# A change to a kernel

A Trainium2 kernel in raw Bass. Each change is traced through the code before it is run; then its result is given, and at the end why.

## The inputs

From the reference program:

~~~python
kernel_name = 'mk_gnn_resnorm_d4_gnn_r8_927f0b'
~~~

The reference program's inputs, by name, type and shape:

~~~text
x: float32 [12500, 64]
src: int32 [200000]
dst: int32 [200000]
edge_attr_64: float32 [200000, 64]
L0_gnn_W: float32 [64, 256]
L0_gnn_att_src: float32 [4, 64]
L0_gnn_att_dst: float32 [4, 64]
L0_gnn_bias: float32 [256]
L0_gnn_Wl: float32 [256, 64]
L0_gnn_bl: float32 [64]
L2_gnn_We_w: float32 [64, 64]
L2_gnn_We_b: float32 [64]
L2_gnn_eps: float32 [1, 1]
L2_gnn_W1: float32 [64, 128]
L2_gnn_b1: float32 [128]
L2_gnn_W2: float32 [128, 64]
L2_gnn_b2: float32 [64]
L3_gnn_Wl1: float32 [128, 64]
L3_gnn_bl1: float32 [128]
L3_gnn_Wr1: float32 [128, 64]
L3_gnn_Wl2: float32 [32, 128]
L3_gnn_bl2: float32 [32]
L3_gnn_Wr2: float32 [32, 128]
L3_gnn_Wl3: float32 [128, 32]
L3_gnn_bl3: float32 [128]
L3_gnn_Wr3: float32 [128, 32]
L3_gnn_Wl4: float32 [64, 128]
L3_gnn_bl4: float32 [64]
L3_gnn_Wr4: float32 [64, 128]
~~~

## The kernel

This version passes the check below. Parts that the changes do not touch are left out, as marked.

~~~python
import math
from contextlib import ExitStack
import concourse.bass as bass
from concourse import mybir
F32 = mybir.dt.float32
BF16 = mybir.dt.bfloat16
F16 = mybir.dt.float16
I16 = mybir.dt.int16
I32 = mybir.dt.int32
ALU = mybir.AluOpType
ACT = mybir.ActivationFunctionType
X_AXIS = mybir.AxisListType.X
P = 128
N_NODES = 12500
N_EDGES = 200000
D = 64
H = 4
HID = 128
LAT = 32
TILES = -(-N_NODES // P)
TAIL = N_NODES - (TILES - 1) * P
NPAD = TILES * P
C = 4
GE = P * C
SLOTS = 8
ROUNDS = -(-N_EDGES // (GE * SLOTS))
GROUPS = ROUNDS * SLOTS
FULL_GROUPS = N_EDGES // GE
EDGE_TAIL_P = (N_EDGES - FULL_GROUPS * GE) // C
TB = 7
BLOCKS = TILES // TB
HALF = TB * P // 2
NEG_SLOPE = 0.2
SCORE_RANGE = 16.0
FAR = -3e38
LN_EPS = 1e-5
GATW = H * D + H + 1
GAT_ROW = D + H
PAIRS = BLOCKS // 2
KT = 49
STEPS = KT // TB
CHUNK = 8
CHUNKS = KT * P // CHUNK
PER_TILE = P // CHUNK
WIDE_ROW = TILES * CHUNK
COLS = GROUPS * C
ROUND_COLS = SLOTS * C
TURN_SHARE = (1 << 16) // TB + 1
PIECES = [14, 14, 14, 7] * 2
PIECE_AT = [sum(PIECES[:j]) for j in range(len(PIECES))]
SRC_HALF = TILES // 2
UNIT = (TILES + 1) * LAT
assert STEPS * TB == KT and 2 * STEPS == BLOCKS and sum(PIECES) == TILES and WIDE_ROW % 2 == 0
assert PAIRS * 2 * TB == TILES and SLOTS % 4 == 0 and SLOTS & (SLOTS - 1) == 0 and (N_EDGES - FULL_GROUPS * GE) % C == 0
class Chain:
    def __init__(self, eng, sem):
        self.eng, self.sem, self.base, self.it, self.per, self.n = eng, sem, 0, 0, 0, 0
    def loop(self, it, per):
        if self.per == 0:
            self.base += self.n
        self.it, self.per, self.n = it, per, 0
    def __call__(self, ins):
        self.n += 1
        ins.then_inc(self.sem, 1)
        self.eng.wait_ge(self.sem, (self.base + self.n) if self.per == 0 else self.it * self.per + (self.base + self.n))
    def start(self, it, per):
        self.base, self.it, self.per, self.n = per, it, per, 0
    def close(self, trips):
        assert self.n == self.per, (self.n, self.per)
        self.base += trips * self.per
        self.it, self.per, self.n = 0, 0, 0
def build(nc, x, edge_attr, src_r, dst_r, dst_b, src_c, dst_c, w, out):
    ctx = ExitStack()
    with ctx:
        def sb(name, shape, dt=F32):
            return ctx.enter_context(nc.sbuf_tensor(name, shape, dt))
        def sem(name):
            return ctx.enter_context(nc.semaphore(name))
# ... lines 79 to 87 left out
        slots_free = {parts: sem(f"slots_free_{parts}") for parts in (1, 3)}
        gathered = {parts: [sem(f"gathered_{parts}_{s}") for s in range(SLOTS)] for parts in (1, 3)}
        for ps in passes:
            dt = F32 if ps["parts"] == 1 else BF16
            ps["table"] = nc.dram_tensor(f"table_{ps['name']}", (NPAD, ps["row"]), dt, kind="Internal").ap()
# ... lines 93 to 97 left out
            else:
                ps["nodes"] = nc.dram_tensor(f"nodes_{ps['name']}", (P, TILES * ps["row"]), BF16, kind="Internal").ap()
        counts = nc.dram_tensor("counts", (KT, P, TILES * P), BF16, kind="Internal").ap()
        ranges = nc.dram_tensor("ranges", (P, TB * 2), I32, kind="Internal").ap()
        STORING = ["gat", "gine", "sage1", "sage2", "sage3"]
# ... lines 103 to 105 left out
        step_sem = {key: sem(key) for key in step_users}
        def block_count(key, name, b):
            return b + (step_users[key].index(name) * BLOCKS + 1)
        tables_before, xp_before, stored = [], [], PAIRS
        for k, ps in enumerate(passes):
# ... lines 111 to 126 left out
        idx_loaded = [sem(f"idx_loaded_{s}") for s in range(SLOTS)]
# ... lines 128 to 150 left out
        X = sb("X", [P, TILES, D])
        ARENA = sb("ARENA", [P, 33602])
        taken = [0]
        def arena(cols, shape=None, dt=F32, at=None):
            if at is None:
                at, taken[0] = taken[0], taken[0] + cols
            assert at + cols <= 33602
            ap = ARENA[:, at:at + cols]
            return ap if dt is F32 else ap.bitcast(dt)
        ACC = arena(TILES * GATW)
        DEG = sb("DEG", [P, TILES])
        RDEG = sb("RDEG", [P, TILES])
        DST = sb("DST", [P, (GROUPS + 1) * C])
        NODE = sb("NODE", [P, TILES])
        TBASE = sb("TBASE", [P, TILES])
        COL = sb("COL", [P, P])
        BEHIND = sb("BEHIND", [P, 1])
        IDENT = sb("IDENT", [P, P])
        ZEROS = sb("ZEROS", [P, GATW], BF16)
        ZERO = ZEROS[:, 0:P]
        SPAN = sb("SPAN", [P, GROUPS + 1, 2], I32)
        SCHED = sb("SCHED", [P, BLOCKS + 2], I32)
        idx = sb("idx", [P, SLOTS, C], I32)
# ... lines 174 to 179 left out
        ONE = sb("ONE", [P, 1])
# ... lines 181 to 185 left out
        VALS = arena(TILES * 3 * H, dt=BF16).rearrange("p (t q k) -> p t q k", t=TILES, q=3)
        ASRC = arena(TILES * 2 * H).rearrange("p (t k) -> p t k", t=TILES)
        WSELF = arena(TILES * H).rearrange("p (t h) -> p t h", t=TILES)
        XP_AT, RING_AT, SLOTS_AT, INDEX_AT = 4 * UNIT, 4 * UNIT + 9408, 4 * UNIT + 9408 + 6272, 4 * UNIT + 9408 + 6272 + 4096
        XP_flat = arena(9408, dt=BF16, at=XP_AT)
        RING = arena(6272, dt=BF16, at=RING_AT).rearrange("p (b v) -> p b v", b=TILES)
        SRC16 = arena((COLS + ROUND_COLS) // 2, dt=I16, at=INDEX_AT)
        taken[0] = 0
        STAGE = arena(TILES * P, dt=BF16)
        MARKS = arena(8 * 512, dt=BF16)
# ... lines 196 to 198 left out
        KEY, AKEY = KEY_pad[:, 0:COLS], AKEY_pad[:, 0:COLS]
        BASES = arena(CHUNKS)
        RANGES = arena(P * TB * 2, dt=I32)
        dst_raw, src_raw, src_rows = arena(COLS, dt=I32), arena(COLS, dt=I32), arena(COLS, dt=I32)
        ends = arena(2 * COLS).rearrange("p (a j) -> p a j", a=2)
        FIRSTS, UPTO = arena(TB), arena(TB)
# ... lines 205 to 209 left out
        DSUM = sb("DSUM", [P, 2, 2 * D])
        MOST = sb("MOST", [P, 2])
        FLAG = sb("FLAG", [P, 1])
        HOTS = sb("HOTS", [P, 2])
        HOTS_I = sb("HOTS_I", [P, 2], I32)
        LASTS = sb("LASTS", [P, BLOCKS])
        TARGETS = sb("TARGETS", [P, STEPS + 1])
        INFO = sb("INFO", [P, 2], I32)
        GAINS = sb("GAINS", [P, STEPS], I32)
        rangev = sb("rangev", [P, 2 * H])
        WIDE = sb("WIDE", [P, 1], I32)
# ... lines 221 to 223 left out
        for k, ps in enumerate(passes):
# ... lines 225 to 244 left out
        def early(rows, cols):
            at = used[0]
            used[0] += cols
            return ACC[0:rows, at:at + cols]
        TOP = early(P, TILES * H).rearrange("p (t h) -> p t h", t=TILES)
# ... lines 250 to 252 left out
        W = early(D, H * D)
# ... lines 254 to 256 left out
        BD = early(P, 2 * P).rearrange("p (a k) -> p a k", a=2)
# ... lines 258 to 265 left out
        MST = sb("MST", [P, 2, D])
        CV = sb("CV", [P, D])
# ... lines 268 to 271 left out
        W2 = sb("W2", [P, D])
        b2 = sb("b2", [P, D])
        S1, S2 = sb("S1", [P, HID]), sb("S2", [HID, 2 * LAT])
        S3, S4 = sb("S3", [2 * LAT, HID]), sb("S4", [HID, 2 * D])
        sb1, sb2 = sb("sb1", [P, 1]), sb("sb2", [P, LAT])
        sb3, sb4 = sb("sb3", [P, 1]), sb("sb4", [P, D])
        hid = bigT[:, TB * P:2 * TB * P]
        def psum(name, cols):
            return ctx.enter_context(nc.psum_tensor(name, [P, cols], F32))
        ps_turn = psum("ps_turn", 2048)
        ps_hid = ps_turn[:, 0:1024]
        ps_dense = [ps_turn[:, 1024:1536], ps_turn[:, 1536:2048]]
        ps_out = psum("ps_out", 1024)
        ps_pair = psum("ps_pair", 1024)
        ps_agg = ps_pair[:, 0:512]
        ps_sums = [ps_out[:, 0:512], ps_agg[:, :], ps_out[:, 512:1024]]
        ps_exp_all = ps_pair[:, 512:1024]
        ps_gat = ps_exp_all[:, 64:64 + TB * D]
        ps_exp = ps_exp_all[:, 0:C * 2 * H].rearrange("p (c k) -> p c k", c=C)
        def units(lo, cols):
            return ARENA[:, lo * UNIT:lo * UNIT + (TILES + 1) * cols].rearrange("p (t k) -> p t k", k=cols)
        acc_of = [ACC[:, :].rearrange("p (t k) -> p t k", k=GATW)] + [
            units({"dev": 0, "gine": 0, "sage1": 0, "sage2": 3, "sage3": 1, "sage4": 0}[ps["name"]], ps["n"]) for ps in passes[1:]]
        Q2, Z, Q4 = units(2, LAT), units(0, LAT), units(2, D)
        const_loads = [
# ... lines 297 to 319 left out
        N_CONST = 16 * len(const_loads)
        block = ctx.enter_context(nc.Block())
        def upper_halves(ap):
            dims = ["a", "b", "c", "d"][:len(ap.shape) - 1]
            lead = " ".join(dims[:-1] + [""]) if len(dims) > 1 else ""
            last = dims[-1]
            axes = f"p {lead}"
            return ap.bitcast(BF16).rearrange(f"{axes}({last} two) -> {axes}{last} two", two=2)[(slice(None),) * len(ap.shape) + (1,)]
        def parts_of(n):
            return big[:, 0:n], big[:, TB * 2 * D:TB * 2 * D + n], tmp_flat[:, 2 * TB * D:2 * TB * D + n]
        def wide(eng):
            return eng.value_load(WIDE[0:1, 0:1], min_val=0, max_val=1)
        def settle(eng):
            eng.sem_inc(waits_passed, 1)
        def load_span(eng, regs, g):
            eng.reg_load(regs, SPAN[0:1, bass.ds(g, 1), :].rearrange("p a b -> p (a b)"))
        def load_spans(eng, spans, s, g):
            if s % 4 == 0:
                for q in range(2):
                    eng.reg_mov(spans[5][q], spans[3][q])
                eng.reg_load([reg for pair in spans[0:5] for reg in pair], SPAN[0:1, bass.ds(g, 5), :].rearrange("p a b -> p (a b)"))
        def this_span(eng, spans, s):
            return span(eng, spans[s % 4])
        def next_span(eng, spans, s):
            return span(eng, spans[s % 4 + 1])
        def last_span(eng, spans, s):
            return span(eng, spans[s % 4 - 1 if s % 4 else 5])
        def span(eng, regs):
            return (eng.snap(regs[0], min_val=0, max_val=TILES - 1), eng.snap(regs[1], min_val=1, max_val=TILES))
        def pieces_before(k, j):
            halves = len(PIECES) // 2
            return sum({"dev": 2 * KT if j < halves else 0}.get(p["name"], KT) for p in passes[1:k] if p["parts"] == 3)
        def units_before(k):
            return sum((4 if p["name"] == "dev" else 2) * KT for p in passes[1:k] if p["parts"] == 3)
        def pieces_of(k, half):
            both = range(len(PIECES))
            if passes[k]["name"] == "dev":
                return both[2 * half:2 * half + 2]
            return both[half * len(PIECES) // 2:(half + 1) * len(PIECES) // 2]
        def load_four(eng, spans, s, g):
            if s % 4 == 0:
                eng.reg_load([reg for pair in spans[0:4] for reg in pair], SPAN[0:1, bass.ds(g, 4), :].rearrange("p a b -> p (a b)"))
            return span(eng, spans[s % 4])
        def turn_registers(eng, name):
            return [eng.alloc_register(f"{name}_{q}") for q in ("turn_gain", "turn_share", "turn_base", "turn_first", "turn_upto")]
        def begin_turns(eng, turns):
            eng.reg_mov(turns[4], 0)
        def begin_step(eng, turns, b):
            gain, share, base, _, upto = turns
            eng.reg_load([gain], GAINS[0:1, bass.ds(b, 1)])
            eng.reg_mov(share, 0)
            eng.reg_mov(base, upto)
        def cold_rounds(eng, turns, r0, cold_round):
            gain, share, base, first, upto = turns
            eng.reg_mov(first, upto)
            eng.reg_add(share, share, gain)
            eng.reg_alu(upto, share, 16, ALU.arith_shift_right)
            eng.reg_add(upto, upto, base)
            first, upto = eng.snap(first, min_val=0, max_val=ROUNDS), eng.snap(upto, min_val=0, max_val=ROUNDS)
            with eng.If(first < upto):
                with eng.Fori(first, upto) as l:
                    cold_round(nc.s_assert_within(l + r0, 0, ROUNDS - 1, skip_runtime_bounds_check_because="upto <= ROUNDS - r0"))
# ... lines 382 to 397 left out
        def late_half(eng, b, late):
            with eng.If(b > 0):
                late(nc.s_assert_within(b - 1, 0, BLOCKS - 1, skip_runtime_bounds_check_because="b > 0"))
        @block.sync
        def _(sp):
            for dst, src in const_loads:
                sp.dma_start(dst, src).then_inc(loaded, 16)
            def feed(k):
                ps = passes[k]
                order = full_order[k]
                def load_dst(s, g):
                    sp.wait_ge(dstb_free, g + 1)
                    sp.dma_start(dstb[:, s % 2, :], dst_b[bass.ds(g, 1), :].rearrange("a e -> (a e)").partition_broadcast(P)).then_inc(dstb_loaded[s % 2], 16)
                def one(i, s, edges):
                    g = i * SLOTS + s
                    sp.wait_ge(ps["slots_free"], g + (order * GROUPS + 1))
                    sp.dma_start(idx[:, s, :], src_r[:, bass.ds(g * C, C)]).then_inc(idx_loaded[s], 16)
                    if ps["name"] == "gat":
                        load_dst(s + 1, g + 1)
                    if ps["name"] == "gine":
                        if not edges:
                            sp.sem_inc(edges_loaded[s], 16)
                        else:
                            sp.dma_start(ps["buf"][0:edges, s, :, D:2 * D],
                                         edge_attr[bass.ds(g * GE, edges * C), :].rearrange("(p c) d -> p c d", c=C)).then_inc(edges_loaded[s], 16)
                if ps["name"] == "gat":
                    load_dst(0, 0)
                if ps["name"] != "gine":
                    with sp.Fori(0, ROUNDS) as i:
                        for s in range(SLOTS):
                            one(i, s, P)
                else:
                    with sp.Fori(0, ROUNDS - 1) as i:
                        for s in range(SLOTS):
                            one(i, s, P)
                    for s in range(SLOTS):
                        g = (ROUNDS - 1) * SLOTS + s
                        one(ROUNDS - 1, s, P if g < FULL_GROUPS else EDGE_TAIL_P if g == FULL_GROUPS else 0)
            def build_sync(sp):
                sp.wait_ge(arena_open, 1)
                sp.dma_start(dst_raw, dst_c).then_inc(raw_loaded, 16)
                sp.dma_start(src_raw, src_c).then_inc(raw_loaded, 16)
                sp.dma_start(src_rows, src_r).then_inc(raw_loaded, 16)
                sp.wait_ge(ranges_in, 1)
                sp.dma_start(ranges, range_ends_i.rearrange("p m a -> p (m a)")).then_inc(ranges_stored, 16)
# ... lines 443 to 456 left out
            def load_piece(j, t, before):
                sp.wait_ge(piece_used[j], t + (before + 1))
                settle(sp)
                return lambda at: sp.dma_start(RING[:, PIECE_AT[j]:PIECE_AT[j] + PIECES[j], :],
                                               counts[bass.ds(t, 1), :, at * P:(at + PIECES[j]) * P].rearrange("a p (b v) -> p (a b) v", b=PIECES[j])
                                               ).then_inc(piece_loaded[j], 16)
# ... lines 463 to 480 left out
                def load_nodes(e, c):
                    sp.wait_ge(table_done, e * (16 * per) + 16 * (before + per))
                    settle(sp)
                    sp.dma_start(XP_flat[:, bass.ds(c * (TB * row), TB * row)], ps["nodes"][:, bass.ds(c * (TB * row), TB * row)]).then_inc(xp_loaded, 16)
# ... lines 485 to 501 left out
            with sp.If(wide(sp) > 0):
                with sp.Fori(0, GROUPS) as g:
                    sp.wait_ge(max_free, g + 1)
                    sp.dma_start(idx[:, 0, :], src_r[:, bass.ds(g * C, C)]).then_inc(max_loaded, 16)
                    sp.dma_start(dstb[:, 0, :], dst_b[bass.ds(g, 1), :].rearrange("a e -> (a e)").partition_broadcast(P)).then_inc(max_loaded, 16)
            feed(0)
# ... lines 508 to 514 left out
        def _(pool):
            pool.iota(COL[:, :], [[1, P]], base=0, channel_multiplier=0, allow_small_or_imprecise_dtypes=True).then_inc(consts_ready, 1)
            pool.iota(TBASE[:, :], [[P, TILES]], base=0, channel_multiplier=0, allow_small_or_imprecise_dtypes=True).then_inc(consts_ready, 1)
            pool.iota(NODE[:, :], [[P, TILES]], base=0, channel_multiplier=1, allow_small_or_imprecise_dtypes=True).then_inc(consts_ready, 1)
            pool.iota(BEHIND[:, :], [[1, 1]], base=TB, channel_multiplier=TB, allow_small_or_imprecise_dtypes=True).then_inc(consts_ready, 1)
            pool.memset(IDENT[:, :], 0.0).then_inc(consts_ready, 1)
            pool.wait_ge(consts_ready, 5)
            pool.affine_select(out=IDENT[:, :], in_=IDENT[:, :], compare_op=ALU.not_equal, fill=1.0, base=0,
                               pattern=[[-1, P]], channel_multiplier=1).then_inc(consts_ready, 1)
            pool.wait_ge(span_in, 1)
            pool.iota(big[:, 0:GROUPS], [[1, GROUPS]], base=0, channel_multiplier=0, allow_small_or_imprecise_dtypes=True).then_inc(group_numbers, 1)
            pool.partition_all_reduce(extreme[:, :, :].rearrange("p a g -> p (a g)"), extreme[:, :, :].rearrange("p a g -> p (a g)"),
                                      P, bass.bass_isa.ReduceOp.max).then_inc(span_red, 1)
# ... lines 528 to 531 left out
            with pool.If(wide(pool) > 0):
                with pool.Fori(0, GROUPS) as g:
                    pool.wait_ge(max_loaded, g * 32 + 32)
                    settle(pool)
                    for c in range(C):
                        pool.indirect_dma_start(passes[0]["buf"][:, 0, c, :], None, passes[0]["table"][:, :],
                                                bass.IndirectOffsetOnAxis(idx[:, 0, c:c + 1], 0)).then_inc(max_gathered, 16)
            def gather(ps, s):
                for c in range(C):
                    pool.indirect_dma_start(ps["buf"][:, s, c, 0:ps["row"]], None, ps["table"][:, :],
                                            bass.IndirectOffsetOnAxis(idx[:, s, c:c + 1], 0)).then_inc(ps["gathered"][s], 16)
            def gather_all(k):
                ps, order = passes[k], full_order[k]
                pool.wait_ge(table_done, 16 * tables_before[k])
                with pool.Fori(0, ROUNDS) as i:
                    for s in range(SLOTS):
                        pool.wait_ge(ps["slots_free"], i * SLOTS + (order * GROUPS + s + 1))
                        pool.wait_ge(idx_loaded[s], i * 16 + (order * ROUNDS * 16 + 16))
                        settle(pool)
                        gather(ps, s)
            def gather_cold(k):
                ps = passes[k]
                pool.wait_ge(table_done, 16 * tables_before[k])
                with pool.Fori(0, pool.value_load(INFO[0:1, 1:2], min_val=1, max_val=ROUNDS)) as i:
                    for s in range(SLOTS):
                        pool.reg_add(taken_slots, taken_slots, 1)
                        pool.wait_ge(ps["slots_free"], pool.snap(taken_slots, min_val=1, max_val=8 * GROUPS))
                        settle(pool)
                        gather(ps, s)
                pool.reg_add(taken_slots, taken_slots, SLOTS - 1)
            def build_pool():
                pool.wait_ge(arena_open, 1)
                pool.iota(spare[0], [[1, COLS]], base=0, channel_multiplier=0, allow_small_or_imprecise_dtypes=True).then_inc(build_numbers, 1)
                pool.iota(iota_f, [[1, WIDE_ROW]], base=0, channel_multiplier=0, allow_small_or_imprecise_dtypes=True).then_inc(build_numbers, 1)
                pool.iota(BASES, [[WIDE_ROW, CHUNKS]], base=0, channel_multiplier=0, allow_small_or_imprecise_dtypes=True).then_inc(build_numbers, 1)
                pool.iota(FIRSTS, [[CHUNK, TB]], base=0, channel_multiplier=CHUNK * TB, allow_small_or_imprecise_dtypes=True).then_inc(build_numbers, 1)
                pool.wait_ge(ends_in, 1)
                pool.partition_all_reduce(ends.rearrange("p a j -> p (a j)"), ends.rearrange("p a j -> p (a j)"),
                                          P, bass.bass_isa.ReduceOp.max).then_inc(ends_red, 1)
                pool.wait_ge(most_in, 1)
                pool.partition_all_reduce(MOST[:, :], MOST[:, :], P, bass.bass_isa.ReduceOp.max).then_inc(most_red, 1)
# ... lines 573 to 582 left out
        def node_tensor(pe, k, b):
            ps = passes[k]
            if ps["name"] in ("dev", "sage2", "sage4"):
                return
            pe.wait_ge(step_sem["stack_ready"], block_count("stack_ready", ps["name"], b))
            settle(pe)
            if ps["name"] == "gat":
                for j in range(2 * TB):
                    last = pe.transpose(ps_turn[:, j * P:(j + 1) * P], big[:, j * P:(j + 1) * P], IDENT[:, :])
                last.then_inc(step_sem["turned"], 1)
                return
            kdim = 2 * LAT if ps["name"] == "sage3" else 2 * D
            for j in range(TB):
                last = pe.transpose(ps_turn[0:kdim, j * P:(j + 1) * P], big[:, j * kdim:(j + 1) * kdim], IDENT[:, :])
            last.then_inc(step_sem["turned"], 1)
            wa = {"gine": W1S, "sage1": S1, "sage3": S3}[ps["name"]]
            wb = {"gine": W2, "sage1": S2, "sage3": S4}[ps["name"]]
            m = {"gine": D, "sage1": 2 * LAT, "sage3": 2 * D}[ps["name"]]
            pe.wait_ge(step_sem["copied"], block_count("copied", ps["name"], b))
            for q in range(2):
                last = pe.matmul(ps_hid[:, 512 * q:512 * q + HALF], wa[:, :], bigT[0:kdim, q * HALF:(q + 1) * HALF], start=True, stop=True)
            last.then_inc(step_sem["hidden"], 1)
            pe.wait_ge(step_sem["relued"], block_count("relued", ps["name"], b))
            for j in range(TB):
                last = pe.matmul(ps_out[:, j * m:(j + 1) * m], hid[:, j * P:(j + 1) * P], wb[:, :], start=True, stop=True)
            last.then_inc(step_sem["product"], 1)
        def gat_product(pe, b):
            pe.wait_ge(step_sem["copied"], block_count("copied", "gat", b))
            settle(pe)
            pe.wait_ge(product_read, b + 1)
            settle(pe)
            for j in range(TB):
                for q in range(2):
                    last = pe.matmul(ps_gat[:, j * D:(j + 1) * D], bigT[:, (2 * j + q) * P:(2 * j + q + 1) * P], MST[:, q, :],
                                     start=(q == 0), stop=(q == 1))
            last.then_inc(step_sem["product"], 1)
        @block.tensor
        def _(pe):
# ... lines 621 to 640 left out
            pe.wait_ge(prep_done, 3)
            pe.matmul(ps_agg[:, 0:P], biasb[:, 0, :], IDENT[:, :], start=True, stop=True).then_inc(prep_t, 1)
            with pe.Fori(0, PAIRS) as b:
                pe.wait_ge(score_in, b + 1)
                settle(pe)
                for q in range(2):
                    for j in range(TB):
                        last = pe.transpose(ps_turn[0:D, q * 1024 + j * P:q * 1024 + (j + 1) * P],
                                            big[:, (q * TB + j) * D:(q * TB + j + 1) * D], IDENT[:, :])
                    last.then_inc(score_t, 1)
                for q in range(2):
                    pe.wait_ge(score_c, b * 2 + (q + 1))
                    for j in range(q * TB, (q + 1) * TB):
                        last = pe.matmul(ps_out[:, j * 2 * H:(j + 1) * 2 * H], bigT[0:D, j * P:(j + 1) * P], Wa[:, :], start=True, stop=True)
                last.then_inc(score_mm, 1)
            def pass_tensor(k):
                ps = passes[k]
                gat = ps["name"] == "gat"
                n, parts, buf = ps["n"], ps["parts"], ps["buf"]
                hots = [onehot[0], onehot[1], onehot_rest] if parts == 1 else [onehot_h[0], onehot_h[1], onehot_rest_h]
                def aggregate(hot, s, done):
                    sums = ps_sums[hot]
                    if gat:
                        upper = upper_halves([*(onehots[:, q, :] for q in range(2)), onehot_rest_flat][hot])
                        for c in range(C):
                            for q in range(3):
                                pe.matmul(sums[:, H * D:H * D + (H if q else H + 1)], upper[:, c * P:(c + 1) * P],
                                          upper_halves(wparts[:, s % 2, c, q, 0:H if q else H + 1]),
# ... lines 669 to 679 left out
                def further_tile(prev):
                    pe.reg_add(rest, rest, 1)
                    count = pe.snap(rest, min_val=1, max_val=GROUPS * TILES)
                    pe.wait_ge(ps["rest_hot"], count)
                    settle(pe)
                    pe.wait_ge(ps["rest_acc"], count)
                    settle(pe)
                    aggregate(2, prev, ps["rest_agg"])
                def second_tile(prev, lo, hi):
                    with pe.If(lo + 1 < hi):
                        further_tile(prev)
                def further_tiles(prev, lo, hi):
                    with pe.If(lo + 2 < hi):
                        with pe.Fori(lo + 2, hi) as t:
                            further_tile(prev)
                def expand(g, lo, hi):
                    pe.wait_ge(logit_ready, g + 1)
                    pe.matmul(ps_exp_all[:, 0:C * 2 * H], ZERO[:, :], ZERO[:, 0:C * 2 * H], start=True, stop=False)
                    with pe.Fori(lo, hi) as t:
                        pe.reg_add(spread, spread, 1)
                        pe.wait_ge(nodehot_ready, pe.snap(spread, min_val=1, max_val=GROUPS * TILES))
                        for c in range(C):
                            for q in range(3):
                                last = pe.matmul(ps_exp[:, c, :], nodehot[:, c * P:(c + 1) * P],
                                                 VALS[:, bass.ds(t, 1), q, :].rearrange("p a k -> p (a k)"),
                                                 start=False, stop=False)
                        last.then_inc(expand_done, 1)
                    pe.matmul(ps_exp_all[:, 0:C * 2 * H], ZERO[:, :], ZERO[:, 0:C * 2 * H],
                              start=False, stop=True).then_inc(expand_open, 1)
                def one_round(i):
                    for s in range(SLOTS):
                        g = i * SLOTS + s
                        load_spans(pe, spans, s, g)
                        last = (s - 1) % SLOTS, *last_span(pe, spans, s)
                        second_tile(*last)
                        if gat:
                            expand(g + 1, *next_span(pe, spans, s))
                        further_tiles(*last)
                        if gat:
                            pe.wait_ge(messages_ready, g * 2 + 2)
                            settle(pe)
                            pe.wait_ge(ps["first_hot"], g + 2)
                        else:
                            pe.wait_ge(ps["gathered"][s], i * (16 * C) + (full_order[k] * ROUNDS + 1) * 16 * C)
                        settle(pe)
                        if ps["name"] == "gine":
                            pe.wait_ge(edges_loaded[s], i * 16 + 16)
                            settle(pe)
                        if not gat:
                            pe.wait_ge(ps["first_hot"], g + 1)
                            settle(pe)
                            pe.wait_ge(ps["first_acc"], g + 1)
# ... lines 732 to 734 left out
                    pe.reg_mov(reg, value)
                pe.wait_ge(pass_open, full_order[k] + 1)
                if gat:
                    pe.reg_mov(spread, 0)
                    pe.sem_inc(expand_done, 1)
                    load_span(pe, spans[0], 0)
                    expand(0, *span(pe, spans[0]))
                pe.matmul(ps_agg[:, 0:n], ZERO[:, :], ZEROS[:, 0:n], start=True, stop=True).then_inc(ps["first_agg"], 1)
                def dense(b, late=None):
                    if late:
                        late()
                    node_tensor(pe, k, b)
                def finish():
                    second_tile(SLOTS - 1, *span(pe, spans[3]))
                    further_tiles(SLOTS - 1, *span(pe, spans[3]))
                sweep(pe, one_round, finish, dense,
                      (lambda b: gat_product(pe, b)) if gat else None)
            def build_tensor():
                half, more = pe.alloc_register("pe_half"), pe.alloc_register("pe_more")
                bounds = [pe.alloc_register(f"pe_bound{q}") for q in range(8)]
                pe.reg_mov(half, 0)
                pe.reg_mov(more, 0)
                pe.wait_ge(ranges_loaded, 16)
                def count(c, marks, opens, closes):
                    for q in range(2):
                        at = (c % 2) * 1024 + q * 512
                        last = pe.matmul(ps_turn[:, at:at + WIDE_ROW // 2], marks[:, 0:P], marks[:, P + q * (WIDE_ROW // 2):P + (q + 1) * (WIDE_ROW // 2)],
                                         start=opens, stop=closes)
                    return last
                with pe.Fori(0, CHUNKS // 4) as i:
                    pe.reg_load(bounds, RANGES[0:1, bass.ds(i * 8, 8)])
                    for c in range(4):
# ... lines 767 to 783 left out
                        settle(pe)
                        count(c, MARKS[:, at + 1024:at + 2048], False, True).then_inc(chunk_done, 1)
            seen, turn, bank = pe.alloc_register("pe_pair"), pe.alloc_register("pe_turn"), pe.alloc_register("pe_bank")
            arrived = pe.alloc_register("pe_arrived")
            turns = turn_registers(pe, "pe")
            def dense_unit(k, t, u, srcs):
                ps = passes[k]
                n = 3 * ps["n"]
                XP = XP_flat[:, 0:srcs * n].rearrange("p (b w) -> p b w", b=srcs)
# ... lines 793 to 803 left out
            def pass_dense(k):
                ps = passes[k]
                n, buf, row = ps["n"], ps["buf"], ps["row"]
                dev = ps["name"] == "dev"
                def cold_round(r):
                    pe.reg_add(arrived, arrived, 16 * C)
                    for s in range(SLOTS):
                        lo, hi = load_four(pe, spans, s, r * SLOTS + s)
                        pe.wait_ge(ps["gathered"][s], pe.snap(arrived, min_val=1, max_val=len(passes) * ROUNDS * 16 * C))
                        settle(pe)
                        with pe.Fori(lo, hi) as t:
                            pe.reg_add(seen, seen, 1)
                            count = pe.snap(seen, min_val=1, max_val=len(passes) * GROUPS * TILES)
                            pe.wait_ge(pair_hot, count)
                            settle(pe)
                            pe.wait_ge(pair_acc, count)
                            settle(pe)
                            hot = onehot_ring[:, bass.ds(pe.snap(turn, min_val=0, max_val=1024), GE)]
                            sums = ps_pair[:, bass.ds(pe.snap(bank, min_val=0, max_val=512), n)]
                            for c in range(C):
                                for q in range(3):
                                    last = pe.matmul(sums, hot[:, c * P:(c + 1) * P], buf[:, s, c, q * n:(q + 1) * n],
                                                     start=(c == 0 and q == 0), stop=(c == C - 1 and q == 2))
                            last.then_inc(pair_agg, 1)
                            pe.reg_alu(turn, turn, 1024, ALU.bitwise_xor)
                            pe.reg_alu(bank, bank, 512, ALU.bitwise_xor)
# ... lines 830 to 875 left out
        def _(act):
# ... lines 877 to 897 left out
            def node_scalar(k, b, blk):
                ps = passes[k]
                name = ps["name"]
                if name in ("gine", "sage1", "sage3"):
                    kdim = 2 * LAT if name == "sage3" else 2 * D
                    bias = {"gine": b1, "sage1": sb1, "sage3": sb3}[name]
                    act.wait_ge(step_sem["turned"], block_count("turned", ps["name"], b))
                    act.activation(bigT[0:kdim, 0:TB * P], ps_turn[0:kdim, 0:TB * P], ACT.Copy).then_inc(step_sem["copied"], 1)
                    act.wait_ge(step_sem["hidden"], block_count("hidden", ps["name"], b))
                    act.activation(hid.rearrange("p (q n) -> p q n", q=2),
                                   ps_hid.rearrange("p (q n) -> p q n", q=2)[:, :, 0:HALF], ACT.Relu,
                                   bias=bias[:, :]).then_inc(step_sem["relued"], 1)
                if name == "dev":
                    act.wait_ge(dev_in, b + 1)
                    act.activation(tmp[:, 1, 0:TB * D], tmp[:, 1, 0:TB * D], ACT.Sqrt).then_inc(dev_out, 1)
                if name in ("gat", "dev", "gine", "sage4"):
                    act.wait_ge(step_sem["var_ready"], block_count("var_ready", ps["name"], b))
                    act.activation(small[:, 2, 0:TB], small[:, 1, 0:TB], ACT.Sqrt).then_inc(step_sem["std_ready"], 1)
                act.wait_ge(rows_ready[k + 1], b + 1)
                if name == "sage4":
# ... lines 918 to 947 left out
            def gat_copy(b, late):
                late()
                act.wait_ge(step_sem["turned"], block_count("turned", "gat", b))
                act.activation(bigT[:, :], ps_turn[:, 0:TB * H * D], ACT.Copy).then_inc(step_sem["copied"], 1)
            for k in range(len(passes)):
                if k == 0:
# ... lines 954 to 968 left out
        def same(dst, src):
            return nc.vector.tensor_scalar(dst, src, 1.0, None, ALU.mult)
        def node_vector(ve, step, k, split, b, blk):
            ps = passes[k]
            name, acc = ps["name"], acc_of[k]
            def blocked(ap):
                return ap[:, bass.ds(blk * TB, TB), :]
            def view(buf, cols):
                return buf.rearrange("p (t k) -> p t k", t=TB) if cols is None else buf[:, 0:TB * cols].rearrange("p (t k) -> p t k", t=TB)
            def bcast(ap, cols):
                return ap.unsqueeze(2).broadcast_to([P, TB, cols])
            def row(ap, cols=D):
                return ap.unsqueeze(1).broadcast_to([P, TB, cols])
            def layer_norm(b, y, dst):
# ... lines 983 to 990 left out
                ve.sem_inc(step_sem["var_ready"], 1)
                ve.wait_ge(step_sem["std_ready"], block_count("std_ready", ps["name"], b))
                step(ve.reciprocal(std, std))
                step(ve.tensor_tensor(dst, y, bcast(std, D), ALU.mult))
                return 8
            def store_parts(cols):
                v = parts_of(TB * cols)
                for q in range(2):
                    step(ve.tensor_tensor(v[q + 1], v[q], upper_halves(v[q]), ALU.subtract))
                ve.sem_inc(rows_ready[k + 1], 1)
# ... lines 1001 to 1006 left out
            if name == "gat":
                ve.wait_ge(step_sem["product"], block_count("product", ps["name"], b))
                step(ve.tensor_tensor(y, view(ps_gat, D), xb, ALU.add))
                ve.sem_inc(product_read, 1)
# ... lines 1011 to 1013 left out
                if not isinstance(b, int):
                    ve.wait_ge(step_sem["turned"], block_count("turned", "gat", b) + 1)
                    settle(ve)
                step(same(both[:, :, 0:D], xb))
# ... lines 1018 to 1038 left out
            if name == "gine":
# ... lines 1040 to 1045 left out
                ve.sem_inc(step_sem["stack_ready"], 1)
                ve.wait_ge(step_sem["product"], block_count("product", ps["name"], b))
                step(ve.tensor_tensor(y, view(ps_out, D), xb, ALU.add))
                step(ve.tensor_tensor(y, y, row(b2[:, :]), ALU.add))
# ... lines 1050 to 1052 left out
            if name == "sage1":
# ... lines 1054 to 1056 left out
                ve.sem_inc(step_sem["stack_ready"], 1)
                ve.wait_ge(step_sem["product"], block_count("product", ps["name"], b))
                prod = view(ps_out, 2 * LAT)
                pv = view(big, LAT)
# ... lines 1061 to 1070 left out
            if name == "sage3":
# ... lines 1072 to 1074 left out
                ve.sem_inc(step_sem["stack_ready"], 1)
                ve.wait_ge(step_sem["product"], block_count("product", ps["name"], b))
                prod = view(ps_out, 2 * D)
                step(ve.tensor_copy(view(big, D), prod[:, :, 0:D]))
# ... lines 1079 to 1102 left out
        def _(ve):
            step, late_step = Chain(ve, chain_sem), Chain(ve, late_chain_sem)
            LATE_STEPS = 14
# ... lines 1106 to 1254 left out
            def split(value, dst, part_axis):
                for q in range(3):
                    step(ve.tensor_copy(part_axis(dst, q), value))
                    if q < 2:
                        step(ve.tensor_tensor(value, value, part_axis(dst, q), ALU.subtract))
# ... lines 1260 to 1266 left out
            def pass_vector(k):
# ... lines 1268 to 1272 left out
                def hot(q, cols, t):
                    return ve.scalar_tensor_tensor(oh[q], DST[:, bass.ds(cols, C)].unsqueeze(2).broadcast_to([P, C, P]),
                                                   TBASE[:, bass.ds(t, 1)], COL[:, :].unsqueeze(1).broadcast_to([P, C, P]),
                                                   ALU.subtract, ALU.is_equal)
                def add(t, q):
                    a = acc[:, bass.ds(t, 1), :]
                    return ve.tensor_tensor(a, a, ps_sums[q][:, 0:n].unsqueeze(1), ALU.add)
                def rest_begin(g, lo, hi):
                    with ve.If(lo + 1 < hi):
                        hot(2, g * C, nc.s_assert_within(lo + 1, 1, TILES - 1, skip_runtime_bounds_check_because="lo + 1 < hi")).then_inc(ps["rest_hot"], 1)
                def sum_last(s, g, lo, hi, frees=True):
                    ve.wait_ge(ps["first_acc"], g + 1)
                    settle(ve)
# ... lines 1286 to 1298 left out
                        ve.sem_inc(ps["slots_free"], 1)
                def spread_dst(i, s, lo, hi):
                    ve.wait_ge(dstb_loaded[s % 2], i * (SLOTS // 2 * 16) + (16 * (s // 2) + 16))
                    settle(ve)
                    with ve.Fori(lo, hi) as t:
                        ve.wait_ge(expand_done, ve.snap(spread, min_val=1, max_val=GROUPS * TILES + 1))
                        ve.tensor_scalar(nodehot[:, :], dstb[:, s % 2, :], NODE[:, bass.ds(t, 1)], None, ALU.is_equal).then_inc(nodehot_ready, 1)
                        ve.reg_add(spread, spread, 1)
# ... lines 1307 to 1340 left out
                def finish():
                    rest_begin(GROUPS, *span(ve, spans[3]))
                    sum_last(0, GROUPS, *span(ve, spans[3]), frees=False)
                    ve.wait_ge(ps["first_acc"], GROUPS + 2)
                    settle(ve)
# ... lines 1346 to 1370 left out
                def dense(b, late_half=None):
                    step.loop(b, per)
                    if gat:
                        gat_normalise(ve, step, b)
                        late_half()
                    else:
                        node_vector(ve, step, k, split, b, b)
                def late(b):
                    late_step.start(b, LATE_STEPS)
                    node_vector(ve, late_step, k, split, b, b)
                    assert late_step.n == late_step.per
# ... lines 1382 to 1438 left out
                def mark(marks, q, j, ready):
                    ve.tensor_scalar(marks[:, P:P + WIDE_ROW], IOTA16, BASES[:, bass.ds(q, 1)], KEY_pad[:, bass.ds(j, 1)],
                                     ALU.add, ALU.is_equal).then_inc(ready, 1)
                    ve.tensor_scalar(marks[:, 0:P], COL16, AKEY_pad[:, bass.ds(j, 1)], None, ALU.is_equal).then_inc(ready, 1)
# ... lines 1443 to 1504 left out
                def take_indices(s, g):
                    ve.tensor_copy(idx[:, s, :], SRC16[:, bass.ds(g * C, C)]).then_inc(ps["slots_free"], 1)
                def hot(cols, t):
                    ring = onehot_ring[:, bass.ds(ve.snap(turn, min_val=0, max_val=1024), GE)].rearrange("p (c v) -> p c v", c=C)
                    return ve.scalar_tensor_tensor(ring, DST[:, bass.ds(cols, C)].unsqueeze(2).broadcast_to([P, C, P]),
                                                   TBASE[:, bass.ds(t, 1)], COL[:, :].unsqueeze(1).broadcast_to([P, C, P]),
                                                   ALU.subtract, ALU.is_equal)
                def add():
                    a = acc[:, bass.ds(ve.snap(prev, min_val=0, max_val=TILES), 1), :]
                    return ve.tensor_tensor(a, a, ps_pair[:, bass.ds(ve.snap(bank, min_val=0, max_val=512), n)].unsqueeze(1), ALU.add)
# ... lines 1515 to 1531 left out
                def flush():
                    ve.reg_add(after, pairs, 1)
                    count = ve.snap(after, min_val=1, max_val=len(passes) * GROUPS * TILES)
                    ve.wait_ge(pair_agg, count)
                    settle(ve)
                    ve.wait_ge(pair_acc, count)
                    settle(ve)
                    step(add())
                    settle(ve)
                    ve.reg_mov(prev, TILES)
                def take_dense(t, u, half):
                    done = u * 2 + (units_before(k) + half + 1)
                    j = pieces_of(k, half)[-1]
                    ve.wait_ge(piece_used[j], u + (pieces_before(k, j) + 2))
                    settle(ve)
                    ve.tensor_reduce(DSUM[:, half, 0:n], ps_dense[half][:, 0:3 * n].rearrange("p (q v) -> p v q", q=3), X_AXIS, ALU.add).then_inc(dense_read, 1)
                    ve.wait_ge(dense_read, done + 2)
                    settle(ve)
                    a = acc[:, bass.ds(t, 1), :]
                    ve.scalar_tensor_tensor(a, DSUM[:, half, 0:n].unsqueeze(1), FLAG[:, 0:1], a, ALU.mult, ALU.add).then_inc(dense_added, 1)
                    ve.wait_ge(dense_added, done)
                    settle(ve)
                def unit(t, u, rounds):
                    take_dense(t, u, 0)
                    if rounds:
                        cold_rounds(ve, turns, r0, cold_round)
                    take_dense(t, u, 1)
# ... lines 1559 to 1596 left out
WEIGHTS = ["L0_gnn_W", "L0_gnn_att_src", "L0_gnn_att_dst", "L0_gnn_bias", "L0_gnn_Wl", "L0_gnn_bl",
# ... lines 1598 to 1600 left out
def kernel(**inputs):
# ... lines 1602 to 1619 left out
    aps = {name: nc.dram_tensor(name, a.shape, mybir.dt.from_np(a.dtype), kind="ExternalInput").ap()
           for name, a in arrays.items()}
    out = nc.dram_tensor("out", (NPAD, D), F32, kind="ExternalOutput").ap()
# ... lines 1623 to 1626 left out
~~~

## The check

Each version is built for the chip and then run in the instruction-level simulator with its race detector on. The run must end, and the outputs must be finite and agree with the reference within bounds. A version can fail by a data race, a semaphore race, a deadlock, NaN or inf, wrong values, a read of memory that it has not written, or a refusal by the build. The simulator fills memory that was never written with NaN and refuses most reads of bytes that still belong to an earlier tile.

## Change 1, to the kernel above

~~~diff
--- before.py
+++ after.py
@@ -46,6 +46,7 @@
 COLS = GROUPS * C
 ROUND_COLS = SLOTS * C
 TURN_SHARE = (1 << 16) // TB + 1
+AHEAD = 5
 PIECES = [14, 14, 14, 7] * 2
 PIECE_AT = [sum(PIECES[:j]) for j in range(len(PIECES))]
 SRC_HALF = TILES // 2
@@ -281,6 +282,7 @@
         ps_turn = psum("ps_turn", 2048)
         ps_hid = ps_turn[:, 0:1024]
         ps_dense = [ps_turn[:, 1024:1536], ps_turn[:, 1536:2048]]
+        ps_fill = ps_turn[:, 2048 - P:2048]
         ps_out = psum("ps_out", 1024)
         ps_pair = psum("ps_pair", 1024)
         ps_agg = ps_pair[:, 0:512]
@@ -408,12 +410,12 @@
                 def load_dst(s, g):
                     sp.wait_ge(dstb_free, g + 1)
                     sp.dma_start(dstb[:, s % 2, :], dst_b[bass.ds(g, 1), :].rearrange("a e -> (a e)").partition_broadcast(P)).then_inc(dstb_loaded[s % 2], 16)
+                def load_idx(s, g):
+                    sp.wait_ge(ps["slots_free"], g + (order * GROUPS + 1))
+                    sp.dma_start(idx[:, s % SLOTS, :], src_r[:, bass.ds(g * C, C)]).then_inc(idx_loaded[s % SLOTS], 16)
                 def one(i, s, edges):
                     g = i * SLOTS + s
-                    sp.wait_ge(ps["slots_free"], g + (order * GROUPS + 1))
-                    sp.dma_start(idx[:, s, :], src_r[:, bass.ds(g * C, C)]).then_inc(idx_loaded[s], 16)
-                    if ps["name"] == "gat":
-                        load_dst(s + 1, g + 1)
+                    load_idx(s, g)
                     if ps["name"] == "gine":
                         if not edges:
                             sp.sem_inc(edges_loaded[s], 16)
@@ -422,10 +424,16 @@
                                          edge_attr[bass.ds(g * GE, edges * C), :].rearrange("(p c) d -> p c d", c=C)).then_inc(edges_loaded[s], 16)
                 if ps["name"] == "gat":
                     load_dst(0, 0)
-                if ps["name"] != "gine":
-                    with sp.Fori(0, ROUNDS) as i:
+                    for s in range(AHEAD):
+                        load_idx(s, s)
+                    with sp.Fori(0, ROUNDS - 1) as i:
                         for s in range(SLOTS):
-                            one(i, s, P)
+                            load_idx(s + AHEAD, i * SLOTS + (s + AHEAD))
+                            load_dst(s + 1, i * SLOTS + (s + 1))
+                    for s in range(SLOTS):
+                        if s + AHEAD < SLOTS:
+                            load_idx(s + AHEAD, (ROUNDS - 1) * SLOTS + s + AHEAD)
+                        load_dst(s + 1, (ROUNDS - 1) * SLOTS + s + 1)
                 else:
                     with sp.Fori(0, ROUNDS - 1) as i:
                         for s in range(SLOTS):
@@ -653,6 +661,9 @@
                     for j in range(q * TB, (q + 1) * TB):
                         last = pe.matmul(ps_out[:, j * 2 * H:(j + 1) * 2 * H], bigT[0:D, j * P:(j + 1) * P], Wa[:, :], start=True, stop=True)
                 last.then_inc(score_mm, 1)
+            def fill(n):
+                for _ in range(n):
+                    pe.matmul(ps_fill, ZERO[:, :], ZERO[:, :], start=True, stop=True)
             def pass_tensor(k):
                 ps = passes[k]
                 gat = ps["name"] == "gat"
@@ -693,10 +704,12 @@
                         with pe.Fori(lo + 2, hi) as t:
                             further_tile(prev)
                 def expand(g, lo, hi):
+                    fill(5)
                     pe.wait_ge(logit_ready, g + 1)
                     pe.matmul(ps_exp_all[:, 0:C * 2 * H], ZERO[:, :], ZERO[:, 0:C * 2 * H], start=True, stop=False)
                     with pe.Fori(lo, hi) as t:
                         pe.reg_add(spread, spread, 1)
+                        fill(5)
                         pe.wait_ge(nodehot_ready, pe.snap(spread, min_val=1, max_val=GROUPS * TILES))
                         for c in range(C):
                             for q in range(3):
@@ -716,6 +729,7 @@
                             expand(g + 1, *next_span(pe, spans, s))
                         further_tiles(*last)
                         if gat:
+                            fill(6)
                             pe.wait_ge(messages_ready, g * 2 + 2)
                             settle(pe)
                             pe.wait_ge(ps["first_hot"], g + 2)
@@ -744,6 +758,9 @@
                     if late:
                         late()
                     node_tensor(pe, k, b)
+                    if gat:
+                        pe.wait_ge(step_sem["copied"], block_count("copied", "gat", b))
+                        settle(pe)
                 def finish():
                     second_tile(SLOTS - 1, *span(pe, spans[3]))
                     further_tiles(SLOTS - 1, *span(pe, spans[3]))
~~~

### Trace

1. The hunks, in order.
- `AHEAD = 5`: a constant.
- `ps_fill = ps_turn[:, 2048 - P:2048]`: a view of columns 1920 to 2047 of `ps_turn`, in that tensor's fourth bank (1536 to 2047). No new allocation.
- `load_idx` is split out of `one`. It keeps the `slots_free` wait and the `idx_loaded` increment, with the slot as `s % SLOTS`. `load_dst` leaves `one`.
- Gat's feed issues five index loads first, then pairs index g+5 with dst g+1, with a peeled last round. The `else` branch now takes every pass other than gat.
- `fill(n)`: n matmuls of ZERO by ZERO into `ps_fill`.
- Fills are added in `expand` (5, and 5 per tile) and before the `messages_ready` wait (6).
- Gat's `dense` on PE gains a wait on `copied` and a `settle`.

2. Index coverage. ROUNDS = ceil(200000 / 4096) = 49 and GROUPS = 392. The prefix loads g = 0 to 4.
- Trip i = 0 loads g = 5 to 12 into slots 5, 6, 7, 0, 1, 2, 3, 4.
- Trip i = 24 loads 197 to 204.
- Trip i = 47 loads 381 to 388.
- The peeled round has `s + AHEAD < SLOTS` for s = 0, 1, 2, so it loads 389, 390, 391.

Every group is loaded once, into slot g % 8. Each `idx_loaded[s]` therefore still gets 49 increments of 16, and pool's `i * 16 + (order * ROUNDS * 16 + 16)` matches.

3. Dst coverage. `load_dst(0, 0)` comes first; the loop gives 1 to 384 and the tail 385 to 392. The old code also ended at row 392, through `load_dst(s + 1, g + 1)` with g = 391. Buffer parity: s + 1 for s = 0 to 7 gives 1, 0, 1, 0, 1, 0, 1, 0, as before. Counts and order on `dstb_loaded` are the same.

4. Can an early index load overwrite indices that a gather still reads? Group g reuses the slot of g-8. The wait is still `sp.wait_ge(ps["slots_free"], g + (order * GROUPS + 1))`. Pool uses the same threshold, `i * SLOTS + (order * GROUPS + s + 1)`, before it overwrites that slot's gather buffer. Only queue position changed; the condition on each load did not. By the same gate, two loads on one `idx_loaded[s]` are not in flight together, because the second waits until the earlier group has been consumed, hence gathered, hence loaded. The partly unprinted `sum_last` carries the increment and is not changed.

5. Can SP now block on `slots_free` while a dst load behind it is needed? `sum_last` in vector trip j sums group j-1: `finish` calls it with GROUPS and `frees=False`. So each pass adds GROUPS increments, and the running value is an initial credit plus j+1. The initial increments are not printed. `pool.reg_add(taken_slots, taken_slots, SLOTS - 1)` in the cold gathers, whose own waits count from `taken_slots`, points to a credit of 7.

With 7, the prefix needs 1 to 5 and does not block, nor do g = 5 and 6 (6 and 7). Index 7 needs 8, hence vector trip 0; dst 0, 1 and 2 have been issued before it. In general index g+5 needs trip g-2, and dst up to g has been issued. PE trip g-2 calls `expand(g + 1)`, which means dst g-1. One dst row is spare, so no cycle closes. The vector's `one_round` is only partly printed; a look-ahead one row deeper would still fit.

6. Does the reverse wait hold? `load_dst(g+1)` waits for `dstb_free` g+2. That depends on earlier spreading by vector, which needs older dst rows and gathers of older groups, whose indices are now further ahead. No cycle there.

7. The wide branch on SP loads `idx[:, 0, :]` ahead of `feed(0)`. The first prefetch into slot 0 has the same `slots_free` wait as before; slots 1 to 4 are not used by that branch. The `else` branch of `feed` calls `one`, whose edge loads depend on the name gine, so any other full pass would still get plain index loads.

8. Fill legality. ZERO is [128, 128] bf16 as both operands, and the output is [128, 128] fp32, 512 bytes inside one bank. TensorE writes PSUM, so the operands are legal. ZEROS used to be read in the pass only after `logit_ready`, while `expand(0)` now reads it after `pass_open` and the whole score phase. The ZEROS memset is not printed; `pass_open` comes late in preparation, so nothing printed shows an early read.

9. Does `start=True` in the fill damage an open sum? The Trainium skill, on PSUM, says a first matmul clears written-bits over the whole 2 KiB bank in the quadrants it writes. The bank is `ps_turn`'s fourth. The group open around the per-tile fills is `ps_exp_all`, in `ps_pair`; `ps_sums` lie in `ps_out` and `ps_pair`. These are different banks, and no gat sum accumulates in `ps_turn`.

10. Does another engine touch bank four while fills run? The same page makes any two engines in one bank and quadrant at once an error, even on disjoint columns, so columns 1920 and up give no protection. Before the pass, score transposes fill columns 1024 to 1919 for q = 1. PE then does `pe.wait_ge(score_c, b * 2 + (q + 1))` for q = 1 before its last products, so those copies out are finished before `expand(0)`. During edge rounds no printed ACT or DVE line reads `ps_turn`. In gat's node phase, `gat_copy` reads columns 0 to 1791, which includes bank four; fills occur only in `expand` and `one_round`. `sweep` is unprinted, but its arguments separate rounds, `finish` and `dense`.

11. The new `copied` wait in `dense`. Could it hang? ACT's `gat_copy(b)` runs `late()` for b-1, then waits for `turned`, which PE has just issued. The late half needs `product` of b-1, which PE issued in `late()` before `node_tensor(b)`. Vector's late half asks for `turned` of block b, also issued. PE's next act is `gat_product(b)`, whose first line is the same `copied` wait. The new wait is therefore one that PE was about to make, and it also puts later PE work after the copy out of bank four.

12. Waits beside the fills: each fill stands before a wait and changes no count, and `spread` still increments once per tile. Fills write zeros that no printed line reads before a fresh `start=True` write. A later user of the bank, `count` with `opens`, comes later on the same PE queue.

13. Weighing. No printed line gives a failure. The riskiest new access is the fill in bank four against ACT's score copies, closed by the `score_c` wait; next is the SP ordering, closed by the dst rows issued ahead. The remaining doubt is in the unprinted initial credit of `slots_free`, the ZEROS write and `sweep`. The forecast is a pass.

Verdict before the run: it passes the check (chance of passing: 84 in 100).

### Result

The version passed the check. It also gave the right result on a Trainium2 chip.

## Why change 1 passed

A near version failed with a data race:

~~~text
PsumBankConflict: PSUM bank conflict (core 0): PE WRITE(ps_turn) and the earlier Activation READ(ps_turn) both use PSUM bank 3, partitions 0-31, and nothing orders them: the earlier instruction is Activation instruction #690 and engine PE is only synchronized with Activation instructions through #689.
Prior Instruction I-9017 : ACT Activation wait:S[turned]>=R[Activation_tmp_8802] out=[dt.float32@bigT_set:[[1792, 128], [1, 1792]]] in=[dt.float32@ps_turn_set:[[2048, 128], [1, 1792]], 0, 1, 0] func=ActivationFunctionType.Copy  update:S[copied]++1
[cut]
~~~

From that version to this one (the hunks that bear on the fault; 4 others are left out):

~~~diff
--- before.py
+++ after.py
@@ -284,5 +283,5 @@
         ps_hid = ps_turn[:, 0:1024]
         ps_dense = [ps_turn[:, 1024:1536], ps_turn[:, 1536:2048]]
-        ps_fill = ps_turn[:, 2 * TB * P:2048]
+        ps_fill = ps_turn[:, 2048 - P:2048]
         ps_out = psum("ps_out", 1024)
         ps_pair = psum("ps_pair", 1024)
@@ -706,10 +705,10 @@
                             further_tile(prev)
                 def expand(g, lo, hi):
-                    fill(3)
+                    fill(5)
                     pe.wait_ge(logit_ready, g + 1)
                     pe.matmul(ps_exp_all[:, 0:C * 2 * H], ZERO[:, :], ZERO[:, 0:C * 2 * H], start=True, stop=False)
                     with pe.Fori(lo, hi) as t:
                         pe.reg_add(spread, spread, 1)
-                        fill(3)
+                        fill(5)
                         pe.wait_ge(nodehot_ready, pe.snap(spread, min_val=1, max_val=GROUPS * TILES))
                         for c in range(C):
@@ -760,4 +759,7 @@
                         late()
                     node_tensor(pe, k, b)
+                    if gat:
+                        pe.wait_ge(step_sem["copied"], block_count("copied", "gat", b))
+                        settle(pe)
                 def finish():
                     second_tile(SLOTS - 1, *span(pe, spans[3]))
~~~

The weak place is `gat_copy`. ACT reads `ps_turn[:, 0:TB * H * D]`, columns 0 to 1791, so its last 256 columns lie in bank 3 (columns 1536 to 2047). `ps_fill` is in the same bank.

The near version's message names that copy (wait on `turned`, update of `copied`, 1792 columns) as unordered with a PE write to `ps_turn`. The PE instruction is cut; likely it is a fill of a later edge round, issued after `node_tensor(pe, k, b)` and before `gat_product(b)`, which holds the other `copied` wait. `sweep` is left out, but `SCHED` and the failure suggest rounds run between those two.

The added `pe.wait_ge(step_sem["copied"], block_count("copied", "gat", b))` in `dense` makes PE wait for the copy before any later fill. Changing `ps_fill` from `2 * TB * P:2048` to `2048 - P:2048` cannot be the cure: 1792 to 2047 and 1920 to 2047 are both bank 3, and neither overlaps the columns copied.

The PSUM rule of the Trainium skill decides: two engines in one bank and quadrant at once collide, even on disjoint columns. The message applies it. The near version on the chip: not run.

The trace in hindsight. Steps 10 and 11 decided it, but missed why the wait is needed. Step 11, "PE's next act is `gat_product(b)`", is false: `late` comes first inside a later `dense`, so that product belongs to a later call, and the near failure shows PE likely writing the bank in between. Its conclusion that the new wait is "one that PE was about to make" falls with it: the wait adds an order that the near version lacked. Step 10's "separate rounds, `finish` and `dense`" leaned on the unprinted `sweep`. Step 13's "riskiest new access is the fill in bank four against ACT's score copies" is false: the conflict reported is with `gat_copy`. Step 5's credit of 7 is a guess; under it the recount holds (index g+5 needs trip g-2). The pass shows no deadlock or early ZEROS read in this run; the credit's value stays unprinted.

To carry over. When filler matmuls are added to a PSUM bank that another engine copies from, find the wait that orders each copy before the next filler on the PE queue; disjoint columns in that bank give no protection.
